# A change to a kernel

A Trainium2 kernel in raw Bass. Each change is traced through the code before it is run; then its result is given, and at the end why.

## The inputs

From the reference program:

~~~python
kernel_name = 'mk_gnn_resnorm_d4_gnn_r32_a93b61'
~~~

The reference program's inputs, by name, type and shape:

~~~text
x: float32 [3125, 256]
src: int32 [50000]
dst: int32 [50000]
edge_attr_50: float32 [50000, 50]
edge_type_2: int32 [50000]
edge_weight: float32 [50000]
L1_gnn_query: float32 [64, 256]
L1_gnn_gate_w1: float32 [512, 256]
L1_gnn_gate_b1: float32 [256]
L1_gnn_gate_w2: float32 [256, 256]
L1_gnn_gate_b2: float32 [256]
L1_gnn_W1: float32 [2, 768, 512]
L1_gnn_q1: float32 [512, 4]
L1_gnn_k1: float32 [512, 4]
L1_gnn_b1: float32 [512]
L1_gnn_W2: float32 [2, 512, 512]
L1_gnn_q2: float32 [512, 4]
L1_gnn_k2: float32 [512, 4]
L1_gnn_b2: float32 [512]
L1_gnn_W3: float32 [2, 512, 128]
L1_gnn_q3: float32 [128, 1]
L1_gnn_k3: float32 [128, 1]
L1_gnn_b3: float32 [128]
L1_gnn_proj_w: float32 [128, 256]
L1_gnn_proj_b: float32 [256]
L2_gnn_aw_W: float32 [256, 256]
L2_gnn_aw_b: float32 [256]
L2_gnn_m1_W: float32 [50, 256]
L2_gnn_m1_b: float32 [256]
L2_gnn_m2_W: float32 [256, 256]
L2_gnn_m2_b: float32 [256]
L2_gnn_o1_W: float32 [256, 256]
L2_gnn_o1_b: float32 [256]
L2_gnn_o2_W: float32 [256, 256]
L2_gnn_o2_b: float32 [256]
L3_gnn_W: float32 [256, 256]
L3_gnn_b: float32 [256]
~~~

## The kernel

This version passes the check below. Parts that the changes do not touch are left out, as marked.

~~~python
from contextlib import ExitStack
import numpy as np
import concourse.bass as bass
from concourse import mybir
F32 = mybir.dt.float32
I32 = mybir.dt.int32
ALU = mybir.AluOpType
ACT = mybir.ActivationFunctionType
AX = mybir.AxisListType
N, E, D = 3125, 50000, 256
P = 125
NT, ET = N // P, E // P
EC = 100
NEC = ET // EC
# ... lines 15 to 18 left out
G = 4
NG = NCH // G
STAGES = NG + 2
NCOL = (STAGES + 2) * G
LV = 6
U = 16
HF = 4
Q4 = U // HF
STEPS = ET + NT - 1
KS = -(-STEPS // U) * U
NODE_SHIFT = 0.5 / P - 0.5
T = 12
NS = KS // T
H4 = 4 * T
MW = 4 * P + 1
TWO_PI_HI, TWO_PI_LO = 6.28125, 0.0019353071795864769
# ... lines 35 to 40 stand in the diff
    for lv in range(LV):
        b = t // (1 << lv)
        masks[:, lv] = ((b[:, None] + 1 == b[None, :]) & (b[None, :] % 2 == 1))[:, None, :]
    ident = np.eye(128, dtype=np.float32)
    masks[:, LV] = ident[:, None, :]
    iota = np.broadcast_to(np.arange(512, dtype=np.float32), (128, 512))
# ... lines 47 to 52 left out
    return dict(c_masks=masks, c_heads=heads, c_ident=ident, c_iota=np.ascontiguousarray(iota), c_column=column, c_tri=tri,
                c_low=np.ascontiguousarray(tri.T))
class Mem:
# ... lines 56 to 64 left out
    def sb(self, name, shape, dt=F32):
        return self.ctx.enter_context(self.nc.sbuf_tensor(f"{self.phase}_{name}_sb", shape, dt))
    def ps(self, name, shape=(128, 512)):
        return self.ctx.enter_context(self.nc.psum_tensor(f"{self.phase}_{name}_ps", list(shape), F32))
    def sem(self, name):
        self.sems.append(self.nc.alloc_semaphore(f"{self.phase}_{name}"))
        return self.sems[-1]
EP, EF = 125, 400
SUBS = 4
WIN = 8
NF = 4
BATCH, NBATCH = 25, 5
SPLIT = 13
def layer0_list(nc, mem, dr, col, turns):
# ... lines 79 to 85 left out
    carry, fresh, rank, place, chunk = (mem.sb(n, [EP, EF]) for n in ("carry", "fresh", "rank", "place", "chunk"))
    planes = mem.sb("planes", [EP, 6, EF])
    offset, total, first = mem.sb("offset", [EP, 1]), mem.sb("total", [EP, 1]), mem.sb("first", [EP, 1])
# ... lines 89 to 93 left out
    NTB = BATCH * SUBS
# ... lines 95 to 108 left out
    vec = nc.vector
    half_rows = (SPLIT, BATCH - SPLIT)
    def pick_tiles(b):
        at = b * NTB
# ... lines 113 to 320 left out
    masks = mem.sb("masks", [128, LV + 1, G, 128])
# ... lines 322 to 344 left out
    vec = nc.vector
# ... lines 346 to 357 left out
            def load(group, q):
                rows = dr["rho"].rearrange("c r -> (c r)")[bass.ds(group * (G * R), G * R)]
                sp.dma_start(rb[q][:].rearrange("p g r -> p (g r)"), rows.partition_broadcast(128)).then_inc(
                    (sems["rb_in0"], sems["rb_in1"])[q], 16)
# ... lines 362 to 571 left out
    shape = [EC, NEC, P]
# ... lines 573 to 576 left out
    k["etile"] = mem.sb("k_etile", [1, KS + U], I32)
# ... lines 578 to 581 left out
    k["place"], k["value"] = mem.sb("k_place", [P, ET], I32), mem.sb("k_value", [P, ET, 2], I32)
    k["bucket"] = mem.sb("k_bucket", [1, KS], I32)
    k["q_row"] = mem.sb("k_q_row", [P, NT], I32)
    k["first"] = mem.sb("k_first", [EC, NEC], I32)
# ... lines 586 to 589 left out
    shape = [EC, NEC, P]
# ... lines 591 to 598 left out
    f = {n: mem.sb("f_" + n, shape) for n in ints}
# ... lines 600 to 617 left out
    landed, floats, counted, placed = (mem.sem("o_" + n) for n in ("landed", "floats", "counted", "placed"))
    stored, back, turned, copied = (mem.sem("o_" + n) for n in ("stored", "back", "turned", "copied"))
    member, summed, taken, cosine = (mem.sem("o_" + n) for n in ("member", "summed", "taken", "cosine"))
    local, ends_made, dl_turned, dl_copied, masked, mask_out = (mem.sem("o_" + n) for n in (
        "local", "ends_made", "dl_turned", "dl_copied", "masked", "mask_out"))
    vec = nc.vector
# ... lines 624 to 663 left out
            vec.memset(keep["etile"][:], 0)
# ... lines 665 to 669 left out
            vec.tensor_copy(keep["first"][:], f["dst"][:, :, 0])
# ... lines 671 to 763 left out
                    vec.tensor_copy(keep["etile"][0:1, 0:KS], ps[0:1, :]).then_inc(taken, 1)
# ... lines 765 to 873 left out
    return dict(pr=projection_buffers(mem, 6, 512, 4), gw1=mem.sb("gw1", [128, 4, D]), gw2=mem.sb("gw2", [128, 2, D]),
                gb1=mem.sb("gb1", [128, 2]), gb2=mem.sb("gb2", [128, 2]), gc=mem.sb("gc", [128, 2]),
                qc=mem.sb("qc", [128, 2]), qb=mem.sb("qb", [128, 2, P]), xb=mem.sb("xb", [P, 2, 512]),
                kb=mem.sb("kb", [P, 2, 8]))
def source_order(nc, mem, dr, keep, gate):
    src, tile, lane = mem.sb("src", [P, ET]), mem.sb("tile", [P, ET]), mem.sb("lane", [P, ET])
    hot, running = mem.sb("hot", [P, NT, ET]), mem.sb("running", [P, NT, ET])
    before, count, base = mem.sb("before", [P, NT]), mem.sb("count", [P, NT]), mem.sb("base", [P, NT])
    place, step = mem.sb("place", [P, ET]), mem.sb("step", [P, ET])
# ... lines 883 to 887 left out
    landed, blanked, cleared, counted, totals, spread, started, passed, listed = (mem.sem(n) for n in (
        "landed", "blanked", "cleared", "counted", "totals", "spread", "begun", "passed", "listed"))
# ... lines 890 to 892 left out
    vec, mm, pr = nc.vector, nc.tensor.matmul, gate["pr"]
# ... lines 894 to 1014 left out
            vec.scalar_tensor_tensor(keep["place"][:], place[:], float(KS), step[:], ALU.mult, ALU.add)
# ... lines 1016 to 1025 left out
def put_queries(nc, qe, keep, t, qsb, sem):
    nc.gpsimd.indirect_dma_start(
        out=qe, out_offset=bass.IndirectOffsetOnAxis(ap=keep["q_row"][:, t:t + 1], axis=0),
        in_=qsb[:, t].rearrange("p r h -> p (r h)"), in_offset=None).then_inc(sem, 16)
def node_tiles(nc, keep, first, count):
    _, tiles = nc.values_load_multi_w_load_instructions(keep["nk"][0:1, bass.ds(first, count)], engines=(mybir.EngineType.DVE,),
                                                        min_val=0, max_val=NT - 1)
    return tiles
def part_tiles(nc, keep, s, engine):
    parts = T // HF
# ... lines 1036 to 1048 stand in the diff
    first = mem.sb("first", [EC, NEC, 2, H])
    flat = agg[0:EC].rearrange("p t f -> p (t f)")
# ... lines 1051 to 1054 left out
    mk = mem.sb("mk", [HT, 3, MW])
    sel = mem.sb("sel", [P, 1, T // HF, HF, P])
# ... lines 1057 to 1059 left out
    hot = mem.sb("hot", [H4, 8 + T])
# ... lines 1061 to 1074 left out
    (landed, held, first_in, edge_in, spread, q_summed, q_taken, blank, cleared) = (nm(n) for n in (
        "landed", "held", "first_in", "edge_in", "spread", "q_summed", "q_taken", "blank", "cleared"))
    cut_made, cut_out = nm("cut_made"), [nm(f"cut_out{p}") for p in range(T // HF)]
    x_in, m_in = [nm(f"x{q}") for q in range(3)], [nm(f"m{q}") for q in range(3)]
    (scored, score_turned, ends_made, ends_listed, carried, carry_turned, ready, exped, grown_made, weights_turned,
     weights_made, mask_used, parted, acted, summed, added) = (nm(n) for n in (
         "scored", "score_turned", "ends_made", "ends_listed", "carried", "carry_turned", "ready", "exped", "grown_made",
# ... lines 1082 to 1087 stand in the diff
            for c in range(NEC):
                nc.gpsimd.indirect_dma_start(
                    out=first[:, c].rearrange("p r h -> p (r h)"), out_offset=None, in_=q_table,
                    in_offset=bass.IndirectOffsetOnAxis(ap=keep["first"][:, c:c + 1], axis=0)).then_inc(first_in, 16)
            for step in range(STEPS):
                q, j = step // T % 3, step % T
                if step >= 3 * T and step % HF == 0:
                    pool.wait_ge(summed, step - 2 * T + HF)
                nc.gpsimd.indirect_dma_start(
                    out=gx[:, q, j, :], out_offset=None, in_=table, in_offset=bass.IndirectOffsetOnAxis(
                        ap=keep["row_step"][:, step:step + 1], axis=0)).then_inc(x_in[q], 16)
        @block.sync
        def _(sp):
# ... lines 1101 to 1105 left out
            sp.dma_start(hot[:], dr["c_heads"]).then_inc(landed, 16)
            for q in range(3):
                sp.dma_start(mk[:, q, :], dr["masks"][q, 0:HT, :]).then_inc(m_in[q], 16)
# ... lines 1109 to 1131 stand in the diff
        def _(act):
            def weights(s):
                act.wait_ge(ready, s + 1)
                nc.scalar.activation(wexp[:], dw[:], ACT.Exp).then_inc(exped, 1)
            def scale(s, q):
                act.wait_ge(weights_made, s + 1)
                for j in range(T):
                    for h in range(H - 1 if j < shared * HF else H):
# ... lines 1140 to 1145 stand in the diff
                nc.scalar.copy(qs[:, :, h], psw[h % 2][0:P, 0:KS]).then_inc(q_taken, 1)
# ... lines 1147 to 1160 stand in the diff
                pe.wait_ge(scored, s + 1)
                pe.nop().then_inc(held, 1)
                nc.tensor.transpose(pst[0:HT, 0:P], al[:].rearrange("p h t -> p (h t)"), ident[0:P, 0:P]).then_inc(
# ... lines 1164 to 1185 left out
            def sums(s, q, p, together):
                n = s * T + p * HF
                for j in range(HF):
# ... lines 1189 to 1196 left out
                    for half in range(banks):
                        at = p * HF + j
# ... lines 1199 to 1203 left out
            pe.nop().then_inc(summed, T)
# ... lines 1205 to 1214 left out
            turn_scores(0)
            list_ends(0)
# ... lines 1217 to 1229 stand in the diff
                            list_ends(s + 1)
                        elif p == 1:
                            turn_carry(s + 1)
                        else:
# ... lines 1234 to 1244 stand in the diff
            vec.memset(ones[:], 1.0)
# ... lines 1246 to 1253 stand in the diff
            for c in range(NEC):
                vec.tensor_copy(qedge[c][:, 0], first[:, c])
# ... lines 1256 to 1342 left out
            def add(n, b, tile, steps):
                dve.wait_ge(summed, n + steps + T)
                here = agg[:, bass.ds(tile, 1), 0:F].rearrange("p o (b f) -> p (o b) f", b=banks)
                vec.tensor_tensor(here, psa[b][0:P, :, 0:BF], here, ALU.add).then_inc(added, steps)
                dve.drain()
            def grow_and_add(n, tile, steps):
                dve.wait_ge(summed, n + steps + T)
                here = agg[:, bass.ds(tile, 1), 0:F].rearrange("p o f -> p (o f)")
                for h in range(H):
                    at, inside = h * (W + 1), h % (H // banks) * (W + 1)
# ... lines 1353 to 1356 left out
            def add_part(s, p, firsts):
                n = s * T + p * HF
                with dve.If(firsts[p] < NT):
                    if p:
# ... lines 1361 to 1374 stand in the diff
                hot_nodes(s, 1)
                firsts = last_head(s, q, 1, loads=True)
                add_part(s, 0, firsts)
                if ahead:
                    spread_over_tiles(s + 1)
                hot_nodes(s, 2)
                last_head(s, q, 2)
# ... lines 1382 to 1387 stand in the diff
                    grow(s + 1)
                    hot_nodes(s + 1, 0)
                add_part(s, 2, firsts)
                if ahead:
                    take_weights(s + 1, nxt)
                    last_head(s + 1, nxt, 0)
# ... lines 1394 to 1399 left out
            hot_nodes(0, 0)
# ... lines 1401 to 1411 stand in the diff
    return dict(stats=mem.sb("stats", [P, 6]), mv=mem.sb("mv", [P, 2]), var=mem.sb("var", [P, 1]),
# ... lines 1413 to 1415 left out
    vec = nc.vector
# ... lines 1417 to 1426 left out
    vec = nc.vector
# ... lines 1428 to 1433 left out
    return dict(blocks=blocks, width=width, heads=heads, outs=outs,
                w=mem.sb("w", [128, blocks, 2, width]), wt=mem.sb("wt", [128, outs, 2, blocks * 128]),
                qk=mem.sb("qk", [128, outs, 2, heads]), wk=mem.sb("wk", [128, blocks, 2, 2 * heads]),
                psx=[mem.ps(f"x{r}") for r in range(2)], psk=mem.ps("k"))
# ... lines 1438 to 1458 left out
def table_row(pr, xsb, r):
    H, W = pr["heads"], pr["width"] // pr["heads"]
# ... lines 1461 to 1464 left out
def nodes_gate(nc, mem, dr, keep, mt, gate):
    LAST, GN, RING = len(GROUPS) - 1, 4, 3
# ... lines 1467 to 1485 left out
    vec, mm = nc.vector, nc.tensor.matmul
# ... lines 1487 to 1647 left out
            def hidden(g):
                n = len(GROUPS[g]) * P
                act.wait_ge(gh_made, g + 1)
                for o in range(2):
                    last = nc.scalar.activation(ght[:, o, 0:n], psg[:, o, 0:n], ACT.Relu, bias=gc[:, o:o + 1])
                last.then_inc(ght_made, 1)
# ... lines 1654 to 1690 left out
            def scale(g):
                dve.wait_ge(rsd_made, g + 1)
                for t in GROUPS[g]:
                    last = vec.tensor_scalar(xn[:, t, :], xn[:, t, :], mv[:, t, 0:1], rsd[:, t:t + 1], ALU.subtract, ALU.mult)
                last.then_inc(x1_made, 1)
# ... lines 1696 to 1740 left out
def nodes_attend(nc, mem, dr, keep, agg, bias, names, width, heads, first):
    F, H = width, heads
    FW, RING, RAW, AHEAD = F + H, 3, 4, 3
# ... lines 1744 to 1758 left out
    vec, mm = nc.vector, nc.tensor.matmul
# ... lines 1760 to 1922 left out
def nodes_mix(nc, mem, dr, keep, agg):
    LAST, GN = len(GROUPS) - 1, 4
# ... lines 1925 to 1935 left out
    psu, psh, psi = mem.ps("u", [128, 2, 512]), mem.ps("h", [128, GN, D]), mem.ps("i")
# ... lines 1937 to 1940 left out
    x_in, grouped = mem.sem("x_in"), mem.sem("grouped")
    h2_out = [mem.sem(f"h2_out{q}") for q in range(2)]
    vec, mm = nc.vector, nc.tensor.matmul
# ... lines 1944 to 1947 left out
    with nc.Block() as block:
# ... lines 1949 to 2063 left out
        def _(dve):
# ... lines 2065 to 2110 left out
            def scale(g):
                dve.wait_ge(rsd_made, g + 1)
                for t in GROUPS[g]:
                    last = vec.tensor_scalar(xa[:, t, :], xb[:, t, :], mv[:, t, 0:1], rsd[:, t:t + 1], ALU.subtract, ALU.mult)
                last.then_inc(x2_made, 1)
# ... lines 2116 to 2133 left out
def quad_tiles(nc, keep, first, count, engine):
    _, values = nc.values_load_multi_w_load_instructions(
        keep["part"][:].rearrange("o s p -> o (s p)")[:, bass.ds(first, count)], engines=(engine,), min_val=0, max_val=NT,
        skip_runtime_bounds_check_because="parts are made on chip as tile numbers below NT, or NT")
# ... lines 2138 to 2171 stand in the diff
            for step in range(STEPS):
                j, n = step % HF, step // HF
                if j == 0 and n >= LAP:
                    pool.wait_ge(ms_made, n - LAP + 1)
                nc.gpsimd.indirect_dma_start(
                    out=gx[:, n % LAP, j, :], out_offset=None, in_=dr["h2"], in_offset=bass.IndirectOffsetOnAxis(
                        ap=keep["src_step"][:, step:step + 1], axis=0)).then_inc(x_in[n % LAP], 16)
        @block.sync
        def _(sp):
            for o in range(2):
                cols = slice(128 * o, 128 * o + 128)
                sp.dma_start(m1[64 * o:64 * o + 50, :], dr["L2_gnn_m1_W"][:, cols]).then_inc(landed, 16)
# ... lines 2184 to 2256 stand in the diff
        def _(act):
            def log(parts):
                for x, lg, _ in parts:
                    nc.scalar.activation(lg[:], x, ACT.Abs)
                act.drain()
                for x, lg, _ in parts:
                    nc.scalar.activation(lg[:], lg[:], ACT.Exp, scale=-1.0)
                act.drain()
                for x, lg, made in parts[::-1]:
                    nc.scalar.activation(lg[:], lg[:], ACT.Ln, scale=0.5, bias=half[0:lg.shape[0], :]).then_inc(made, 1)
# ... lines 2267 to 2305 stand in the diff
                    last = vec.tensor_tensor(here, ps3[0:P, j, :], here, ALU.add)
                    dve.drain()
                    return last
# ... lines 2309 to 2324 stand in the diff
                    if runs(i, r):
# ... lines 2326 to 2328 left out
            for q in range(2):
                vec.memset(ea[:, q], 1.0)
            vec.memset(half[:], 0.5)
            dve.drain()
            dve.nop().then_inc(ea_free, 1)
# ... lines 2334 to 2339 left out
def nodes_filter(nc, mem, dr, keep, agg):
    LAST, GN = len(GROUPS) - 1, 4
# ... lines 2342 to 2344 left out
    b1, half = mem.sb("b1", [128, 2]), mem.sb("half", [128, 1])
    b2, b3 = mem.sb("b2", [P, D]), mem.sb("b3", [P, D])
    ident = mem.sb("ident", [128, 128])
    at, lg, f1, h1 = (mem.sb(n, [128, 2, GN * P]) for n in ("at", "lg", "f1", "h1"))
    x3t, hs = mem.sb("x3t", [128, 2, GN * P]), mem.sb("hs", [P, 2, GN, D + 1])
    xr = mem.sb("xr", [P, NT, D])
    psa, psf = mem.ps("a", [128, 2, 512]), mem.ps("f", [128, 2, 512])
    pso, psh = mem.ps("o", [128, GN, D]), mem.ps("h", [128, GN, D])
    (landed, powered, blank, turned, at_made, hid, log_made, f1_made, h1_made, o_made, o_taken, var_made, rsd_made, x3_made,
     x3_turned, x3t_made, table, h3_made, x3_out, x_in) = (mem.sem(n) for n in (
         "landed", "powered", "blank", "turned", "at_made", "hid", "log_made", "f1_made", "h1_made", "o_made", "o_taken",
         "var_made", "rsd_made", "x3_made", "x3_turned", "x3t_made", "table", "h3_made", "x3_out", "x_in"))
    grouped = mem.sem("grouped")
    h3_out = [mem.sem(f"h3_out{q}") for q in range(2)]
    vec, mm = nc.vector, nc.tensor.matmul
# ... lines 2360 to 2407 left out
            def hidden(g):
                n = len(GROUPS[g]) * P
                pe.wait_ge(at_made, g + 1)
                if g:
                    pe.wait_ge(f1_made, g)
                for o in range(2):
                    for b in range(2):
                        last = mm(psf[:, o, 0:n], w1[:, b, 128 * o:128 * o + 128], at[:, b, 0:n], start=(b == 0), stop=(b == 1))
                last.then_inc(hid, 1)
# ... lines 2417 to 2525 left out
            def scale(g):
                dve.wait_ge(rsd_made, g + 1)
                for t in GROUPS[g]:
                    last = vec.tensor_scalar(xr[:, t, :], xr[:, t, :], mv[:, t, 0:1], rsd[:, t:t + 1], ALU.subtract, ALU.mult)
                last.then_inc(x3_made, 1)
# ... lines 2531 to 2554 left out
def source_mean(nc, mem, dr, keep, agg):
    W, RING = D + 1, 4
    HALVES = STEPS // HF
    TURNS, LEFT = divmod(HALVES, RING)
    gx = mem.sb("gx", [P, RING, HF, W])
    grouped = mem.sb("grouped", [P, KS, 2], I32)
    lane, sel = mem.sb("lane", [P, KS]), mem.sb("sel", [P, 2, HF, P])
# ... lines 2562 to 2566 left out
    listed, landed, x3_in, sel_made, summed, added, var_made, root_made, made, done = (mem.sem(n) for n in (
        "listed", "landed", "x3_in", "sel_made", "summed", "added", "var_made", "root_made", "made", "done"))
    x_in = [mem.sem(f"x{q}") for q in range(RING)]
    vec = nc.vector
# ... lines 2571 to 2573 left out
    with nc.Block() as block:
# ... lines 2575 to 2615 left out
        def _(dve):
# ... lines 2617 to 2664 left out
            for t in range(NT):
                last = vec.tensor_scalar(res[:, t, :], x3[:, t, :], mv[:, t, 0:1], root[:, t:t + 1], ALU.subtract, ALU.mult)
                if t % GROUP == GROUP - 1:
                    last.then_inc(made, 1)
def build(nc, dr):
    for name, shape in (("rho", (NCOL, R)), ("ends", (ET,)), ("masks", (NS, H4, MW)), ("x0", (N, D)), ("x1", (N, D)),
                        ("x2", (N, D)), ("x3", (N, D)), ("xw", (2 * N, 520)), ("xw1", (2 * N, 130)), ("q", (N, 8)),
                        ("q1", (N, 2)), ("qe", (E + N, 8)), ("qe1", (E + N, 2)), ("h1", (N, 512)), ("h2", (N, D)),
# ... lines 2673 to 2678 stand in the diff
    with phase("keep") as keeper:
# ... lines 2680 to 2687 left out
        keep = edge_lists(keeper)
# ... lines 2689 to 2733 left out
    dr = {n: nc.dram_tensor("in_" + n, a.shape, mybir.dt.from_np(a.dtype), kind="ExternalInput").ap()
          for n, a in arrays.items()}
# ... lines 2736 to 2739 left out
~~~

## The check

Each version is built for the chip and then run in the instruction-level simulator with its race detector on. The run must end, and the outputs must be finite and agree with the reference within bounds. A version can fail by a data race, a semaphore race, a deadlock, NaN or inf, wrong values, a read of memory that it has not written, or a refusal by the build. The simulator fills memory that was never written with NaN and refuses most reads of bytes that still belong to an earlier tile. The race detector takes semaphore waits and drains, with what follows from them, as order. Queue order serves between TensorE's matmuls and transposes, except in the row-tile case below; on another engine it does not order a compute instruction's write after an earlier compute instruction's read, whatever the distance. It also counts as data races, when nothing orders them, two engines on one PSUM bank and 32-partition quadrant, reads included; two matmuls from different row tiles of one tiling mode into one bank and quadrant; and two Pool instructions in which different Q7 cores both read or both write the same 16 partitions, the cores being counted from each operand's start partition. A wait on an engine's compute instruction covers its earlier compute instructions. Most reads of SBUF or PSUM bytes last written under another tensor's name are refused, padding included.

## Change 1, to the kernel above

~~~diff
--- before.py
+++ after.py
@@ -35,6 +35,10 @@
 ROUND = 12582912.0
 PI_SAFE = 3.1415925
 BIG = 1.0e30
+LAP = 7
+STORED = 3
+PAIRS = STEPS // (LAP * HF) * 2
+PEEL = 6
 def host_constants():
     t = np.arange(R) % K
     masks = np.zeros((128, LV + 1, G, 128), np.float32)
@@ -1036,13 +1040,105 @@
     _, values = nc.values_load_multi_w_load_instructions(
         keep["part"][:].rearrange("o s p -> o (s p)")[:, bass.ds(s * parts, parts)], engines=(engine,), min_val=0, max_val=NT)
     return values
+FRING = 6
+def filter_buffers(mem):
+    P2 = 2 * P
+    fl = dict(ea=mem.sb("f_ea", [64, 3, P2]), m1=mem.sb("f_m1", [64, D]), m2=mem.sb("f_m2", [128, 2, D]), mb=mem.sb("f_mb", [P, D]),
+              half=mem.sb("f_half", [128, 1]), lgh=[mem.sb(f"f_lgh{q}", [128, 2 * P2]) for q in range(2)],
+              h1=[mem.sb(f"f_h{q}", [128, 2 * P2]) for q in range(2)], lgf=[mem.sb(f"f_lgf{q}", [P, 2 * D]) for q in range(2)],
+              f2=[mem.sb(f"f_f{q}", [P, 2 * D]) for q in range(FRING)], psh=[mem.ps(f"f_h{q}") for q in range(2)],
+              psf=mem.ps("f_f"))
+    fl.update({n: mem.sem("f_" + n) for n in ("landed", "ea_free", "hid", "log1", "h1_made", "filt", "f2_made", "log2", "f_made")})
+    fl["e_in"] = [mem.sem(f"f_e{q}") for q in range(3)]
+    fl["out"] = [mem.sem(f"f_out{q}") for q in range(FRING)]
+    return fl
+def pair_runs(i, c):
+    return not isinstance(i, int) or 0 <= c < PAIRS
+def filter_weights(sp, fl, dr):
+    sp.dma_start(fl["m1"][0:50, :], dr["L2_gnn_m1_W"]).then_inc(fl["landed"], 16)
+    sp.dma_start(fl["m1"][50:51, :], dr["L2_gnn_m1_b"].rearrange("(o c) -> o c", o=1)).then_inc(fl["landed"], 16)
+    sp.dma_start(fl["m2"][:], dr["L2_gnn_m2_W"].rearrange("(b p) o -> p b o", p=128)).then_inc(fl["landed"], 16)
+    sp.dma_start(fl["mb"][:], dr["L2_gnn_m2_b"].partition_broadcast(P)).then_inc(fl["landed"], 16)
+def filter_load(nc, sp, fl, dr, keep, i, c):
+    if pair_runs(i, c):
+        if c >= 3:
+            sp.wait_ge(fl["hid"], i * PEEL + c - 2)
+        first = i * (PEEL // 2 * LAP * HF) + c // 2 * (LAP * HF) + STORED * HF + c % 2 * 2
+        for j in range(2):
+            tile = sp.value_load(keep["etile"][0:1, bass.ds(first + j, 1)], min_val=0, max_val=ET - 1)
+            sp.dma_start(fl["ea"][0:50, c % 3, j * P:(j + 1) * P], dr["ea_t"][:, bass.ds(tile * P, P)]).then_inc(fl["e_in"][c % 3], 16)
+def filter_store(sp, fl, dr, i, c):
+    if pair_runs(i, c):
+        sp.wait_ge(fl["f_made"], i * PEEL + c + 1)
+        sp.dma_start(dr["wf"][:, bass.ds((i * PEEL + c) * (2 * D), 2 * D)], fl["f2"][c % FRING][:]).then_inc(
+            fl["out"][c % FRING], 16)
+def filter_products(nc, pe, fl, i, c):
+    mm, P2 = nc.tensor.matmul, 2 * P
+    if pair_runs(i, c):
+        pe.wait_ge(fl["e_in"][c % 3], i * (32 * PEEL // 3) + 32 * (c // 3 + 1))
+        if c >= 2:
+            pe.wait_ge(fl["h1_made"], i * PEEL + c - 1)
+        for o in range(2):
+            last = mm(fl["psh"][c % 2][:, o * P2:(o + 1) * P2], fl["m1"][0:51, 128 * o:128 * o + 128], fl["ea"][0:51, c % 3, :],
+                      start=True, stop=True)
+        last.then_inc(fl["hid"], 1)
+    u = c - 2
+    if pair_runs(i, u):
+        pe.wait_ge(fl["h1_made"], i * PEEL + u + 1)
+        if u >= 1:
+            pe.wait_ge(fl["f2_made"], i * PEEL + u)
+        for j in range(2):
+            for b in range(2):
+                last = mm(fl["psf"][0:P, j * D:(j + 1) * D], fl["h1"][u % 2][:, b * P2 + j * P:b * P2 + j * P + P], fl["m2"][:, b, :],
+                          start=(b == 0), stop=(b == 1))
+        last.then_inc(fl["filt"], 1)
+def filter_logs(nc, act, fl, i, c):
+    parts = []
+    u = c - 1
+    if pair_runs(i, u):
+        act.wait_ge(fl["hid"], i * PEEL + u + 1)
+        parts.append((fl["psh"][u % 2][:, 0:4 * P], fl["lgh"][u % 2], fl["log1"]))
+    u = c - 4
+    if pair_runs(i, u):
+        act.wait_ge(fl["f2_made"], i * PEEL + u + 1)
+        parts.append((fl["f2"][u % FRING][:], fl["lgf"][u % 2], fl["log2"]))
+    if not parts:
+        return
+    for x, lg, _ in parts:
+        nc.scalar.activation(lg[:], x, ACT.Abs)
+    act.drain()
+    for _, lg, _ in parts:
+        nc.scalar.activation(lg[:], lg[:], ACT.Exp, scale=-1.0)
+    act.drain()
+    for _, lg, made in parts:
+        nc.scalar.activation(lg[:], lg[:], ACT.Ln, scale=0.5, bias=fl["half"][0:lg.shape[0], :]).then_inc(made, 1)
+def filter_sides(nc, dve, fl, i, c):
+    vec = nc.vector
+    u = c - 2
+    if pair_runs(i, u):
+        dve.wait_ge(fl["log1"], i * PEEL + u + 1)
+        if u >= 2:
+            dve.wait_ge(fl["filt"], i * PEEL + u - 1)
+        vec.scalar_tensor_tensor(fl["h1"][u % 2][:], fl["psh"][u % 2][:, 0:4 * P], 0.0, fl["lgh"][u % 2][:], ALU.max,
+                                 ALU.add).then_inc(fl["h1_made"], 1)
+    u = c - 3
+    if pair_runs(i, u):
+        dve.wait_ge(fl["filt"], i * PEEL + u + 1)
+        if u >= FRING:
+            dve.wait_ge(fl["out"][u % FRING], i * (16 * PEEL // FRING) + 16 * (u // FRING))
+        vec.tensor_tensor(fl["f2"][u % FRING][:].rearrange("p (j f) -> p j f", j=2), fl["psf"][0:P, :].rearrange("p (j f) -> p j f", j=2),
+                          fl["mb"][:].unsqueeze(1).broadcast_to([P, 2, D]), ALU.add).then_inc(fl["f2_made"], 1)
+    u = c - 5
+    if pair_runs(i, u):
+        dve.wait_ge(fl["log2"], i * PEEL + u + 1)
+        here = fl["f2"][u % FRING][:]
+        vec.scalar_tensor_tensor(here, here, 0.0, fl["lgf"][u % 2][:], ALU.max, ALU.add).then_inc(fl["f_made"], 1)
 def attention(nc, mem, dr, keep, agg, heads, width, layer):
     H, W = heads, width // heads
     F, HT, PART = H * (W + 1), heads * T, P * 2 * heads
     table, q_table, qe = (dr[n if H == 4 else n + "1"] for n in ("xw", "q", "qe"))
     shared = 2 if H == 4 else 0
     banks = 2 if H == 4 else 1
-    turn = 6 if H == 4 else 3
     BF = F // banks
     gx = mem.sb("gx", [P, 3, T, F + H])
     qs = mem.sb("qs", [P, KS, H])
@@ -1082,6 +1178,7 @@
          "weights_turned", "weights_made", "mask_used", "parted", "acted", "summed", "added"))
     vec, mm = nc.vector, nc.tensor.matmul
     PARTS = T // HF
+    fl = filter_buffers(mem) if H == 1 else None
     with nc.Block() as block:
         @block.gpsimd
         def _(pool):
@@ -1109,23 +1206,39 @@
             edges = qe[0:E, :].rearrange("(c p l) s -> c p (l s)", p=EC, l=P)
             for c in range(NEC):
                 sp.dma_start(flat[:, c * PART:(c + 1) * PART], edges[c]).then_inc(edge_in, 16)
-            def store_cuts(s):
+            def next_mask(s, q):
+                sp.wait_ge(mask_used, s + 1)
+                sp.dma_start(mk[:, q, :], dr["masks"][bass.ds(s + 3, 1), 0:HT, :].rearrange(
+                    "o p c -> p (o c)")).then_inc(m_in[q], 16)
+            def block_with_filters(s, q, i, c, last=False):
+                filter_load(nc, sp, fl, dr, keep, i, c)
                 for p in range(PARTS):
                     sp.wait_ge(cut_made, s * PARTS + p + 1)
                     sp.dma_start(dr["hots"][:, bass.ds((s * T + p * HF) * P, HF * P)], cuts[:, p].rearrange("p j n -> p (j n)")).then_inc(
                         cut_out[p], 16)
-            with sp.Fori(0, NS // 3 - 1) as i:
-                for q in range(3):
-                    sp.wait_ge(mask_used, 3 * i + q + 1)
-                    sp.dma_start(mk[:, q, :], dr["masks"][bass.ds(3 * i + q + 3, 1), 0:HT, :].rearrange(
-                        "o p c -> p (o c)")).then_inc(m_in[q], 16)
-                    if H == 1:
-                        store_cuts(3 * i + q)
+                    if p == 0 and not last:
+                        next_mask(s, q)
+                filter_store(sp, fl, dr, i, c - 6)
             if H == 1:
-                for s in range(NS - 3, NS):
-                    store_cuts(s)
+                filter_weights(sp, fl, dr)
+                sp.wait_ge(fl["ea_free"], 1)
+                for s in range(PEEL):
+                    block_with_filters(s, s % 3, 0, s)
+                with sp.Fori(0, NS // PEEL - 2) as i:
+                    for q in range(PEEL):
+                        block_with_filters(i * PEEL + PEEL + q, q % 3, i, PEEL + q)
+                for s in range(NS - PEEL, NS):
+                    block_with_filters(s, s % 3, 0, s, s + 3 >= NS)
+                for c in range(NS, PAIRS + 6):
+                    filter_store(sp, fl, dr, 0, c - 6)
                 for p in range(PARTS):
                     sp.wait_ge(cut_out[p], 16 * (NS + 1))
+                for q in range(FRING):
+                    sp.wait_ge(fl["out"][q], 16 * len(range(q, PAIRS, FRING)))
+            else:
+                with sp.Fori(0, NS // 3 - 1) as i:
+                    for q in range(3):
+                        next_mask(3 * i + q, q)
             for q in range(3):
                 sp.wait_ge(m_in[q], 16 * (NS // 3))
         @block.scalar
@@ -1140,6 +1253,8 @@
                         here = gx[:, q, j, h * (W + 1):(h + 1) * (W + 1)]
                         last = nc.scalar.activation(here, here, ACT.Copy, scale=wt[q][:, h, j:j + 1])
                     last.then_inc(acted, 1)
+            if H == 1:
+                nc.scalar.preload_act_table_set("natural_log_exp_and_others")
             act.wait_ge(blank, 1)
             for h in range(H):
                 act.wait_ge(q_summed, h + 1)
@@ -1147,14 +1262,28 @@
             nc.scalar.activation(agg[:, 0:spread_tiles, 0:F], zero[:].unsqueeze(2).broadcast_to([P, spread_tiles, F]),
                                  ACT.Copy).then_inc(cleared, 1)
             weights(0)
-            with act.Fori(0, NS // 3 - 1) as i:
+            def block_with_filters(s, q, i, c, last=False):
+                scale(s, q)
+                if not last:
+                    weights(s + 1)
+                filter_logs(nc, act, fl, i, c)
+            if H == 1:
+                for s in range(PEEL):
+                    block_with_filters(s, s % 3, 0, s)
+                with act.Fori(0, NS // PEEL - 2) as i:
+                    for q in range(PEEL):
+                        block_with_filters(i * PEEL + PEEL + q, q % 3, i, PEEL + q)
+                for s in range(NS - PEEL, NS):
+                    block_with_filters(s, s % 3, 0, s, s == NS - 1)
+            else:
+                with act.Fori(0, NS // 3 - 1) as i:
+                    for q in range(3):
+                        scale(3 * i + q, q)
+                        weights(3 * i + q + 1)
                 for q in range(3):
-                    scale(3 * i + q, q)
-                    weights(3 * i + q + 1)
-            for q in range(3):
-                scale(NS - 3 + q, q)
-                if q < 2:
-                    weights(NS - 2 + q)
+                    scale(NS - 3 + q, q)
+                    if q < 2:
+                        weights(NS - 2 + q)
         @block.tensor
         def _(pe):
             def turn_scores(s):
@@ -1217,13 +1346,13 @@
             turn_carry(0)
             turn_weights(0, 0)
             turn_scores(1)
-            def block_of(s, q, ahead):
+            def block_of(s, q, ahead, filters=None):
                 tiles = part_tiles(nc, keep, s, mybir.EngineType.PE)
                 for p in range(PARTS):
                     pe.wait_ge(parted, s * PARTS + p + 1)
                     with pe.If(tiles[p] < NT):
                         sums(s, q, p, True)
-                    with pe.If(tiles[p] > NT - 1):
+                    with pe.Else():
                         sums(s, q, p, False)
                     if ahead:
                         if p == 0:
@@ -1234,11 +1363,23 @@
                             turn_weights(s + 1, (q + 1) % 3)
                 if ahead > 1:
                     turn_scores(s + 2)
-            with pe.Fori(0, NS // 3 - 1) as i:
+                if filters is not None:
+                    filter_products(nc, pe, fl, filters[0], filters[1])
+            if H == 1:
+                pe.wait_ge(fl["landed"], 16 * 4)
+                for s in range(PEEL):
+                    block_of(s, s % 3, 2, (0, s))
+                with pe.Fori(0, NS // PEEL - 2) as i:
+                    for q in range(PEEL):
+                        block_of(i * PEEL + PEEL + q, q % 3, 2, (i, PEEL + q))
+                for s in range(NS - PEEL, NS):
+                    block_of(s, s % 3, min(2, NS - 1 - s), (0, s))
+            else:
+                with pe.Fori(0, NS // 3 - 1) as i:
+                    for q in range(3):
+                        block_of(3 * i + q, q, 2)
                 for q in range(3):
-                    block_of(3 * i + q, q, 2)
-            for q in range(3):
-                block_of(NS - 3 + q, q, 2 - q)
+                    block_of(NS - 3 + q, q, 2 - q)
         @block.vector
         def _(dve):
             dve.wait_ge(landed, 48)
@@ -1246,8 +1387,13 @@
             vec.memset(zero[:], 0.0)
             vec.memset(state_f[:, 0:1], -BIG)
             vec.memset(state_b[:], -BIG)
+            if H == 1:
+                vec.memset(fl["ea"][:], 1.0)
+                vec.memset(fl["half"][:], 0.5)
             dve.drain()
             dve.nop().then_inc(blank, 1)
+            if H == 1:
+                dve.nop().then_inc(fl["ea_free"], 1)
             vec.memset(agg[:, spread_tiles:NT + 1, 0:F], 0.0)
             dve.wait_ge(first_in, 16 * NEC)
             dve.wait_ge(edge_in, 16 * NEC)
@@ -1361,14 +1507,14 @@
                         add(n, p, firsts[p], HF)
                     else:
                         grow_and_add(n, firsts[0], HF)
-                with dve.If(firsts[p] > NT - 1):
+                with dve.Else():
                     tiles = node_tiles(nc, keep, n, HF)
                     for j in range(HF):
                         if p or j:
                             add(n + j, (p + j) % 3, tiles[j], 1)
                         else:
                             grow_and_add(n, tiles[0], 1)
-            def block_of(s, i, q, ahead):
+            def block_of(s, i, q, ahead, filters=None):
                 nxt, later = (q + 1) % 3, (q + 2) % 3
                 if ahead:
                     spread_in_tiles(s + 1, nxt, i + (q + 1) // 3 + 1)
@@ -1382,6 +1528,8 @@
                 add_part(s, 1, firsts)
                 if ahead:
                     shift(s + 1, nxt)
+                if filters is not None:
+                    filter_sides(nc, dve, fl, filters[0], filters[1])
                 if ahead > 1:
                     score(s + 2, later, i + (q + 2) // 3 + 1)
                 if ahead:
@@ -1401,11 +1549,21 @@
             take_weights(0, 0)
             last_head(0, 0, 0)
             dve.wait_ge(cleared, 1)
-            with dve.Fori(0, NS // turn - 1) as i:
-                for q in range(turn):
-                    block_of(turn * i + q, i * (turn // 3) + q // 3, q % 3, 2)
-            for s in range(NS - turn, NS):
-                block_of(s, s // 3, s % 3, min(2, NS - 1 - s))
+            if H == 1:
+                dve.wait_ge(fl["landed"], 16 * 4)
+                for s in range(PEEL):
+                    block_of(s, s // 3, s % 3, 2, (0, s))
+                with dve.Fori(0, NS // PEEL - 2) as i:
+                    for q in range(PEEL):
+                        block_of(i * PEEL + PEEL + q, i * (PEEL // 3) + (PEEL + q) // 3, q % 3, 2, (i, PEEL + q))
+                for s in range(NS - PEEL, NS):
+                    block_of(s, s // 3, s % 3, min(2, NS - 1 - s), (0, s))
+            else:
+                with dve.Fori(0, NS // PEEL - 1) as i:
+                    for q in range(PEEL):
+                        block_of(PEEL * i + q, i * (PEEL // 3) + q // 3, q % 3, 2)
+                for s in range(NS - PEEL, NS):
+                    block_of(s, s // 3, s % 3, min(2, NS - 1 - s))
 def rows(ap, t, base=0):
     return ap[bass.ds(t * P + base, P), :]
 def norm_buffers(mem):
@@ -2138,34 +2296,45 @@
     return values
 def filter_sum(nc, mem, dr, keep, agg):
     C4 = HF * P
-    LAP = 4
     QUADS = STEPS // HF
-    LOOPS = (QUADS - 6) // LAP
+    MADE = LAP - 1
+    LOOPS = QUADS // LAP - 1
+    TOTAL = QUADS - QUADS // LAP
+    MS = [0, 1, 0, 1, 0, 1, 2]
     gx = mem.sb("gx", [P, LAP, HF, D])
     ea = mem.sb("ea", [128, 2, HF, P])
     m1, m2, mb = mem.sb("m1", [128, 128]), mem.sb("m2", [128, 2, D]), mem.sb("mb", [P, D])
     half = mem.sb("half", [128, 1])
     lg1, h1 = ([mem.sb(f"{n}{q}", [128, 2, C4]) for q in range(2)] for n in ("lg1", "h1"))
-    f2, lg2, ms = ([mem.sb(f"{n}{q}", [P, HF, D]) for q in range(2)] for n in ("f2", "lg2", "ms"))
-    sel = mem.sb("sel", [P, 2, HF, P])
+    f2, lg2 = ([mem.sb(f"{n}{q}", [P, HF, D]) for q in range(2)] for n in ("f2", "lg2"))
+    ms = [mem.sb(f"ms{q}", [P, HF, D]) for q in range(3)]
+    wf = mem.sb("wf", [P, HF, D])
+    sel = mem.sb("sel", [P, LAP, HF, P])
     ps1, ps2, ps3 = [mem.ps(f"1{q}", [128, 2, 512]) for q in range(2)], mem.ps("2", [128, HF, D]), mem.ps("3", [128, HF, D])
     (landed, ea_free, hid, log1_made, h1_made, filt, f2_made, log2_made, ms_made,
      summed, added) = (mem.sem(n) for n in (
          "landed", "ea_free", "hid", "log1_made", "h1_made", "filt", "f2_made", "log2_made", "ms_made",
          "summed", "added"))
-    x_in = [mem.sem(f"x{q}") for q in range(LAP)]
-    e_in, hot_in = ([mem.sem(f"{n}{q}") for q in range(2)] for n in ("e", "hot"))
+    w_in = mem.sem("w_in")
+    x_in, hot_in = ([mem.sem(f"{n}{q}") for q in range(LAP)] for n in ("x", "hot"))
+    e_in = [mem.sem(f"e{q}") for q in range(2)]
     vec, mm = nc.vector, nc.tensor.matmul
     def runs(i, r):
         return not isinstance(i, int) or 0 <= LAP * i + r < QUADS
-    def later(i, r, first):
-        return not isinstance(i, int) or LAP * i + r >= first
+    def computed(i, k):
+        return not isinstance(i, int) or 0 <= MADE * i + k < TOTAL
+    def later(i, k, first):
+        return not isinstance(i, int) or MADE * i + k >= first
+    def place(k):
+        return k // MADE * LAP + k % MADE + (k % MADE >= STORED)
     def laps(engine, lap):
         lap(-1, LAP)
         with engine.Fori(0, LOOPS) as i:
             lap(i, LAP)
         for i in range(LOOPS, -(-QUADS // LAP)):
             lap(i, min(LAP, QUADS - i * LAP))
+    def made_in(count):
+        return [(r, r - (r > STORED)) for r in range(count)]
     with nc.Block() as block:
         @block.gpsimd
         def _(pool):
@@ -2184,73 +2353,86 @@
                 sp.dma_start(m1[64 * o + 50:64 * o + 51, :], dr["L2_gnn_m1_b"].rearrange("(o c) -> o c", o=1)[:, cols]).then_inc(landed, 16)
             sp.dma_start(m2[:], dr["L2_gnn_m2_W"].rearrange("(b p) o -> p b o", p=128)).then_inc(landed, 16)
             sp.dma_start(mb[:], dr["L2_gnn_m2_b"].partition_broadcast(P)).then_inc(landed, 16)
-            def load(i, r):
-                if runs(i, r):
-                    if later(i, r, 2):
-                        sp.wait_ge(hid, i * LAP + r - 1)
+            def load(i, k):
+                if computed(i, k):
+                    _, tiles = nc.values_load_multi_w_load_instructions(
+                        keep["etile"][0:1, bass.ds((i * LAP + place(k)) * HF, HF)], engines=(mybir.EngineType.SP,), min_val=0,
+                        max_val=ET - 1, skip_runtime_bounds_check_because="edge tiles are made on chip within 0 and ET - 1")
+                    if later(i, k, 2):
+                        sp.wait_ge(hid, i * MADE + k - 1)
                     for j in range(HF):
-                        tile = sp.value_load(keep["etile"][0:1, bass.ds((i * LAP + r) * HF + j, 1)], min_val=0, max_val=ET - 1)
                         for o in range(2):
-                            sp.dma_start(ea[64 * o:64 * o + 50, r % 2, j, :], dr["ea_t"][:, bass.ds(tile * P, P)]).then_inc(e_in[r % 2], 16)
+                            sp.dma_start(ea[64 * o:64 * o + 50, k % 2, j, :], dr["ea_t"][:, bass.ds(tiles[j] * P, P)]).then_inc(e_in[k % 2], 16)
             def load_hots(i, r):
                 if runs(i, r):
-                    if later(i, r, 2):
-                        sp.wait_ge(summed, i * LAP + r - 1)
-                    sp.dma_start(sel[:, r % 2].rearrange("p j n -> p (j n)"), dr["hots"][:, bass.ds((i * LAP + r) * (HF * P), HF * P)]).then_inc(
-                        hot_in[r % 2], 16)
+                    if not isinstance(i, int) or i * LAP + r >= LAP:
+                        sp.wait_ge(summed, i * LAP + r - LAP + 1)
+                    sp.dma_start(sel[:, r % LAP].rearrange("p j n -> p (j n)"), dr["hots"][:, bass.ds((i * LAP + r) * (HF * P), HF * P)]).then_inc(
+                        hot_in[r % LAP], 16)
+            def load_made(i):
+                if runs(i, STORED):
+                    if not isinstance(i, int) or i:
+                        sp.wait_ge(ms_made, i * LAP + STORED + 1 - LAP)
+                    sp.dma_start(wf[:].rearrange("p j f -> p (j f)"), dr["wf"][:, bass.ds(i * (HF * D), HF * D)]).then_inc(w_in, 16)
             def lap(i, count):
-                for r in range(count):
-                    load(i, r + 5)
-                    load_hots(i, r + 2)
+                for r, k in made_in(count):
+                    if r == STORED:
+                        load_made(i + 1)
+                    else:
+                        load(i, k + 5)
+                    load_hots(i, r + LAP)
             sp.wait_ge(ea_free, 1)
-            load(-1, 4)
             laps(sp, lap)
             for q in range(2):
-                sp.wait_ge(e_in[q], 32 * HF * (QUADS // 2))
-                sp.wait_ge(hot_in[q], 16 * (QUADS // 2))
+                sp.wait_ge(e_in[q], 32 * HF * len(range(q, TOTAL, 2)))
+            for q in range(LAP):
+                sp.wait_ge(hot_in[q], 16 * len(range(q, QUADS, LAP)))
+            sp.wait_ge(w_in, 16 * (PAIRS // 2))
         @block.tensor
         def _(pe):
-            def hidden(i, r):
-                if runs(i, r):
-                    pe.wait_ge(e_in[r % 2], i * (LAP // 2 * 32 * HF) + (r // 2 + 1) * (32 * HF))
-                    if later(i, r, 2):
-                        pe.wait_ge(h1_made, i * LAP + r - 1)
+            def hidden(i, k):
+                if computed(i, k):
+                    pe.wait_ge(e_in[k % 2], i * (MADE // 2 * 32 * HF) + (k // 2 + 1) * (32 * HF))
+                    if later(i, k, 2):
+                        pe.wait_ge(h1_made, i * MADE + k - 1)
                     for o in range(2):
-                        last = mm(ps1[r % 2][:, o, 0:C4], m1[64 * o:64 * o + 51, :],
-                                  ea[64 * o:64 * o + 51, r % 2].rearrange("p j e -> p (j e)"), start=True, stop=True)
+                        last = mm(ps1[k % 2][:, o, 0:C4], m1[64 * o:64 * o + 51, :],
+                                  ea[64 * o:64 * o + 51, k % 2].rearrange("p j e -> p (j e)"), start=True, stop=True)
                     last.then_inc(hid, 1)
-            def filters(i, r):
-                if runs(i, r):
-                    pe.wait_ge(h1_made, i * LAP + r + 1)
-                    if later(i, r, 1):
-                        pe.wait_ge(f2_made, i * LAP + r)
+            def filters(i, k):
+                if computed(i, k):
+                    pe.wait_ge(h1_made, i * MADE + k + 1)
+                    if later(i, k, 1):
+                        pe.wait_ge(f2_made, i * MADE + k)
                     for j in range(HF):
                         for b in range(2):
-                            last = mm(ps2[0:P, j, :], h1[r % 2][:, b, j * P:j * P + P], m2[:, b, :], start=(b == 0), stop=(b == 1))
+                            last = mm(ps2[0:P, j, :], h1[k % 2][:, b, j * P:j * P + P], m2[:, b, :], start=(b == 0), stop=(b == 1))
                     last.then_inc(filt, 1)
             def sums(i, r, tile):
                 def ready():
                     pe.wait_ge(ms_made, i * LAP + r + 1)
                     pe.wait_ge(added, i * LAP + r + 1)
-                    pe.wait_ge(hot_in[r % 2], i * (LAP // 2 * 16) + (r // 2 + 1) * 16)
+                    pe.wait_ge(hot_in[r], i * 16 + 16)
                 with pe.If(tile < NT):
                     ready()
                     for j in range(HF):
-                        last = mm(ps3[0:P, 0, :], sel[:, r % 2, j, :], ms[r % 2][:, j, :], start=(j == 0), stop=(j == HF - 1))
+                        last = mm(ps3[0:P, 0, :], sel[:, r, j, :], ms[MS[r]][:, j, :], start=(j == 0), stop=(j == HF - 1))
                     last.then_inc(summed, 1)
-                with pe.If(tile > NT - 1):
+                with pe.Else():
                     ready()
                     for j in range(HF):
-                        last = mm(ps3[0:P, j, :], sel[:, r % 2, j, :], ms[r % 2][:, j, :], start=True, stop=True)
+                        last = mm(ps3[0:P, j, :], sel[:, r, j, :], ms[MS[r]][:, j, :], start=True, stop=True)
                     last.then_inc(summed, 1)
             def lap(i, count):
                 if runs(i, 0):
                     tiles = quad_tiles(nc, keep, i * LAP, count, mybir.EngineType.PE)
-                for r in range(count):
-                    hidden(i, r + 4)
+                for r, k in made_in(count):
+                    if r != STORED:
+                        hidden(i, k + 4)
                     if runs(i, r):
                         sums(i, r, tiles[r])
-                    filters(i, r + 3)
+                    if r != STORED:
+                        filters(i, k + 3)
             pe.wait_ge(landed, 16 * 6)
             laps(pe, lap)
         @block.scalar
@@ -2267,39 +2449,47 @@
             hidden = [(ps1[q][:, :, 0:C4], lg1[q], log1_made) for q in range(2)]
             filters = [(f2[q][:], lg2[q], log2_made) for q in range(2)]
             def lap(i, count):
-                for r in range(count):
+                for r, k in made_in(count):
+                    if r == STORED:
+                        continue
                     parts = []
-                    if runs(i, r + 1):
-                        act.wait_ge(f2_made, i * LAP + r + 2)
-                        parts.append(filters[(r + 1) % 2])
-                    if runs(i, r + 3):
-                        act.wait_ge(hid, i * LAP + r + 4)
-                        parts.append(hidden[(r + 3) % 2])
+                    if computed(i, k + 1):
+                        act.wait_ge(f2_made, i * MADE + k + 2)
+                        parts.append(filters[(k + 1) % 2])
+                    if computed(i, k + 3):
+                        act.wait_ge(hid, i * MADE + k + 4)
+                        parts.append(hidden[(k + 3) % 2])
                     log(parts)
             nc.scalar.preload_act_table_set("natural_log_exp_and_others")
             act.wait_ge(ea_free, 1)
             laps(act, lap)
         @block.vector
         def _(dve):
-            def make_h1(i, r):
-                if runs(i, r):
-                    dve.wait_ge(log1_made, i * LAP + r + 1)
-                    if later(i, r, 2):
-                        dve.wait_ge(filt, i * LAP + r - 1)
-                    vec.scalar_tensor_tensor(h1[r % 2][:], ps1[r % 2][:, :, 0:C4], 0.0, lg1[r % 2][:], ALU.max, ALU.add).then_inc(
+            def make_h1(i, k):
+                if computed(i, k):
+                    dve.wait_ge(log1_made, i * MADE + k + 1)
+                    if later(i, k, 2):
+                        dve.wait_ge(filt, i * MADE + k - 1)
+                    vec.scalar_tensor_tensor(h1[k % 2][:], ps1[k % 2][:, :, 0:C4], 0.0, lg1[k % 2][:], ALU.max, ALU.add).then_inc(
                         h1_made, 1)
-            def make_f2(i, r):
-                if runs(i, r):
-                    dve.wait_ge(filt, i * LAP + r + 1)
-                    vec.tensor_tensor(f2[r % 2][:], ps2[0:P], mb[:].unsqueeze(1).broadcast_to([P, HF, D]), ALU.add).then_inc(
+            def make_f2(i, k):
+                if computed(i, k):
+                    dve.wait_ge(filt, i * MADE + k + 1)
+                    vec.tensor_tensor(f2[k % 2][:], ps2[0:P], mb[:].unsqueeze(1).broadcast_to([P, HF, D]), ALU.add).then_inc(
                         f2_made, 1)
             def products(i, r):
                 if runs(i, r):
-                    dve.wait_ge(log2_made, i * LAP + r + 1)
-                    vec.scalar_tensor_tensor(f2[r % 2][:], f2[r % 2][:], 0.0, lg2[r % 2][:], ALU.max, ALU.add)
-                    dve.drain()
-                    dve.wait_ge(x_in[r % LAP], i * (16 * HF) + (r // LAP + 1) * (16 * HF))
-                    vec.tensor_tensor(ms[r % 2][:], f2[r % 2][:], gx[:, r % LAP], ALU.mult).then_inc(ms_made, 1)
+                    at, k = r % LAP, r // LAP * MADE + r % LAP - (r % LAP > STORED)
+                    if at == STORED:
+                        dve.wait_ge(w_in, i * 16 + 16)
+                        made = wf
+                    else:
+                        dve.wait_ge(log2_made, i * MADE + k + 1)
+                        made = f2[k % 2]
+                        vec.scalar_tensor_tensor(made[:], made[:], 0.0, lg2[k % 2][:], ALU.max, ALU.add)
+                        dve.drain()
+                    dve.wait_ge(x_in[at], i * (16 * HF) + (r // LAP + 1) * (16 * HF))
+                    vec.tensor_tensor(ms[MS[at]][:], made[:], gx[:, at], ALU.mult).then_inc(ms_made, 1)
             def add(i, r, tile):
                 def one(to, j):
                     here = agg[:, bass.ds(to, 1), 0:D].rearrange("p o f -> p (o f)")
@@ -2309,16 +2499,17 @@
                 with dve.If(tile < NT):
                     dve.wait_ge(summed, i * LAP + r + 1)
                     one(tile, 0)
-                with dve.If(tile > NT - 1):
+                with dve.Else():
                     dve.wait_ge(summed, i * LAP + r + 1)
                     tiles = node_tiles(nc, keep, (i * LAP + r) * HF, HF)
                     for j in range(HF):
                         one(tiles[j], j)
                 dve.nop().then_inc(added, 1)
             def lap(i, count):
-                for r in range(count):
-                    make_f2(i, r + 2)
-                    make_h1(i, r + 3)
+                for r, k in made_in(count):
+                    if r != STORED:
+                        make_f2(i, k + 2)
+                        make_h1(i, k + 3)
                     if r == 0 and runs(i, 0):
                         tiles = quad_tiles(nc, keep, i * LAP, count, mybir.EngineType.DVE)
                     products(i, r + 1)
@@ -2673,6 +2864,7 @@
                         ("h3", (N, D + 1))):
         dr[name] = nc.dram_tensor("scratch_" + name, shape, F32, kind="Internal").ap()
     dr["hots"] = nc.dram_tensor("scratch_hots", (P, KS * P), F32, kind="Internal").ap()
+    dr["wf"] = nc.dram_tensor("scratch_wf", (P, PAIRS * 2 * D), F32, kind="Internal").ap()
     dr["grouped"] = nc.dram_tensor("scratch_grouped", (P * KS, 2), I32, kind="Internal").ap()
     def phase(name):
         return Mem(nc, name)
~~~

### Trace

1. Hunks in order.
- Constants: LAP=7, STORED=3, PEEL=6. STEPS=424, so PAIRS=424//28*2=30.
- New helpers: SBUF `ea` (3 slots), `lgh`, `h1`, `lgf` (2 each), `f2` (6 slots); PSUM `psh` x2 and `psf`; semaphores `hid`, `log1`, `h1_made`, `filt`, `f2_made`, `log2`, `f_made`, `e_in[3]`, `out[6]`.
- Attention, H == 1: SP, ACT, PE and DVE each get one filter stage per block, with 6 blocks peeled at each end. Two `If`s become `If`/`Else`.
- `filter_sum`: seven-quad laps with quad 3 of each read from DRAM `wf`; `sel`, `gx`, `hot_in` and `x_in` get 7 slots, `ms` gets 3.
- Build: DRAM `wf` of (P, 30*512).

2. Block numbering. NS=36. Peeled s=0..5 use i=0, c=s. `Fori(0, NS // PEEL - 2)` is four trips, with c=6..11 and s=6i+c, so s=6..29. The tail s=30..35 uses i=0, c=s. Pairs 0..29 load at s=c, and `filter_store(..., c - 6)` stores pair 29 at s=35. `range(NS, PAIRS + 6)` is empty. All 30 pairs are covered.

3. Is the `ea` ring safe? Pair c waits `hid >= i*PEEL + c - 2`, which means pair c-3 has been read. `if c >= 3` is true for all c in the loop (6..11). PE waits for `64i + 32*(c//3+1)`: pair 6 asks 96 at i=0, the third fill of slot 0, and pair 12 (i=1, c=6) asks 160, the fifth. Rows 0..50 are written: row 50 by the memset to 1.0, which SP awaits through `ea_free`, and rows 0..49 by the DMA. Step addresses: pair 29 gives 14*28+12+2=406 and 407, inside `etile`.

4. Middle stages in block s. PE does hidden(s) and filt(s-2). ACT does log1(s-1) and log2(s-4). DVE does h1(s-2), f2(s-3) and the final op on s-5. DVE at s asks for filt of s-3, issued by PE at the end of block s-1. That PE stage asks for h1 of s-3 and f2 of s-4, both from DVE block s-1. ACT block s asks for hid s-1 and f2 of s-4, both from block s-1. DVE block s asks for log1 of s-2 and log2 of s-5, both from ACT block s-1. Each points backwards, so no cycle shows in the printed lines. `psh` reuse waits on h1 of c-2, whose counted DVE op follows the log it needed. `psf` reuse waits `f2_made >= u`. The guards `c >= 2`, `u >= 1` and `u >= 2` are all true for loop values (c>=6, c-2>=4).

5. The `f2` ring. Writer: DVE, `u = c - 3`, slot u%6. Readers: ACT, DVE, and the store DMA, which increments `out[u % 6]`. The guard is `if u >= FRING`, with FRING=6. In the loop c=6..11, so the Python value u is 3..8. Trip i=0: u=3,4,5 are pairs 3,4,5, first uses, and no wait is due. u=6 waits `out[0] >= 16`, right. Trip i=1: u=3 is really pair 9, slot 3. The guard tests 3 >= 6, is false at build time, and no wait is emitted. Pair 9 overwrites `f2[3]`, which the DMA of pair 3 reads. The same holds for pairs 10 and 11 at i=1, and for u=3,4,5 at i=2 and 3.

6. Can another wait order it? Pair 3 is stored by SP in block 9 after `f_made >= 4`; that wait orders DVE before the DMA, not the DMA before DVE. Pair 9 is written by DVE in block 12. Before it, DVE has waited `out[0]`, `out[1]` and `out[2]` >= 16, for pairs 0, 1 and 2. `out[3]` is first waited by DVE in the tail, at u=27 (`>= 64`). `log1`, `filt` and `log2` come from engines that never wait on `out`. SP itself waits on `out` only at the end.

7. DVE presumably waits on `cut_out` in left-out lines, for cut DMAs issued later on the SP queue. Does that imply the earlier store has finished? The Trainium skill's DMA page says completion is not FIFO per issuing engine and names the completion semaphore as the ordering an author has. Its note on strongly ordered increments could protect real data if both DMAs use the same engines, but the stated detector takes order from semaphore waits and drains. The access therefore stays an unordered read and write of `f2[3]`. Time normally separates them by about three blocks, so the values would likely be right.

8. `filter_sum` indices. QUADS=106, TOTAL=91, LOOPS=14. Lap -1 loads computed k=0..4 and hots 0..6; `place(6)` is 7, so with i=-1 it gives quad 0. Quad 105 is k=90, loaded in lap 14. Each `e_in` slot gains 128 per load and 384 per lap, matching `MADE // 2 * 32 * HF`. `load_made(i + 1)` waits `ms_made >= 7i+4`, the multiply that reads `wf` for lap i. The 15 loads match `16 * (PAIRS // 2)`.

9. `ms` slots [0,1,0,1,0,1,2] then 0: neighbours differ at the lap edge. An older slot is at least two quads back, and its sums are awaited by the earlier add. `sel` slot r waits for summed of seven quads before. SP's wait for quad 3 at r=3 leaves computed k up to 7 loaded, while DVE's making of quad 3 needs PE only through k=5. No deadlock.

10. Legality and space. Each `psh` and `psf` is one bank, 500 or 512 fp32 columns; groups inside are opened one after another. The full attention bank total is left out. New attention SBUF is about 32 KB and the `filter_sum` growth about 31 KB; the totals cannot be formed. `Else` directly follows its `If`. The `wf` layout, pair c at 512c, agrees with quad i at 1024i, and the stores are awaited before the phase ends.

11. Weighing. Counts, addresses and dependencies close in both phases. What stays open is `if u >= FRING`, tested on a loop-relative u, which drops the `out` wait for pairs 9..11, 15..17 and 21..23. It is met first in block 12 of the H == 1 attention, before `filter_sum`. The forecast is a data race between the store DMA's read of `f2[3]` and DVE's rewrite. The doubt is whether a later DMA's completion on the same queue is credited as order.

Verdict before the run: it fails with a data race (chance of passing: 17 in 100).

### Result

The version passed the check. It also gave the right result on a Trainium2 chip.

## Why change 1 passed

A near version failed with a semaphore race:

~~~text
SemaphoreRace: Pool (I-38315) clears semaphore 144:sum3_f_e0 from 352 to 0 but is not ordered after these increments of it, which may then land after it:
  SP (I-27764) (incremented it to 336)
  SP (I-27784) (incremented it to 352)
~~~

From that version to this one:

~~~diff
--- before.py
+++ after.py
@@ -1212,5 +1212,5 @@
                     "o p c -> p (o c)")).then_inc(m_in[q], 16)
             def block_with_filters(s, q, i, c, last=False):
-                filter_load(nc, sp, fl, dr, keep, i, c + 2)
+                filter_load(nc, sp, fl, dr, keep, i, c)
                 for p in range(PARTS):
                     sp.wait_ge(cut_made, s * PARTS + p + 1)
@@ -1223,6 +1223,4 @@
                 filter_weights(sp, fl, dr)
                 sp.wait_ge(fl["ea_free"], 1)
-                for c in range(2):
-                    filter_load(nc, sp, fl, dr, keep, 0, c)
                 for s in range(PEEL):
                     block_with_filters(s, s % 3, 0, s)
~~~

The near version's message concerns `e_in[0]`. Inside `Fori`, `pair_runs` returns true for any c, because i is no `int`. With `c + 2`, four trips load pairs 8 to 31, although PAIRS is 30. Pair 30 adds 32 to `f_e0`, from 320 to 352. PE's last wait on it, for pair 27, asks 3*64 + 32*4 = 320, so nothing orders the later clear after those two increments. With `filter_load(nc, sp, fl, dr, keep, i, c)` the last trip stops at 6*3 + 11 = 29, and each `e_in` ends at an awaited 320. The rule comes from the message.

The ring `f2` is the other risk. For loop-relative u = 3, 4, 5 the guard `if u >= FRING` emits no `out` wait. Pair 9 is written after `filt >= 10`. PE computes that product at c = 11, after its `e_in[2]` wait for pair 11, whose loads SP issues after the store of pair 3 at block 9. The same chain covers pairs 10, 11, 15 to 17 and 21 to 23. On the chip, by the skill's engine rule, the 50-row loads use 10 engines and the 125-row store the lowest 5 of them; a later completion there means the earlier read is finished. Whether the checker credits this chain is not shown. In the near version SP issues the loads of pair 11 in block 9 before the store of pair 3, so this chain is absent there, yet the message printed for it is only the semaphore race. Order may also come from waits on `cut_out` in left-out lines, whose DMAs follow the store on SP.

The trace in hindsight. Step 6 went wrong. It dismissed `filt` as coming from an engine that never waits on `out`, without following what PE does wait on. `pe.wait_ge(fl["e_in"][c % 3], ...)` stands before the product of `u = c - 2` in the same stage, and the loads it awaits follow `filter_store` of pair u-6 on SP. That ties DVE's rewrite to a DMA queued behind the store. Step 7 then left the access unordered, although the skill limits "completion is not FIFO" to engines the later DMA does not use; 125 rows give 5 engines and 50 rows give 10, both the lowest-numbered. Step 5's account of the missing `out` waits is correct. Step 2 reached the right range of pairs but did not note that `pair_runs` checks nothing inside `Fori`, the very place where the near version failed.

To carry over. When a ring's reuse wait is missing in a rolled loop, follow every wait of the producing engines to later DMAs on the same queue and compare their engine sets before calling a race. Where a range guard is always true for a loop register, compute the last trip's index and match every DMA increment with a wait.
